# Sharing the softmax-variance statistics of the first and last attention batches between VectorE and ScalarE

A Trainium2 kernel in raw Bass, reviewed for correctness before it was run.

## The reference

~~~python
import numpy as np
import jax
import jax.numpy as jnp
def _softmax(x, axis=-1):
    return jax.nn.softmax(x, axis=axis)
def _gelu(x):
    return jax.nn.gelu(x, approximate=True)
def _silu(x):
    return jax.nn.silu(x)
def _sigmoid(x):
    return jax.nn.sigmoid(x)
def _layernorm(x, axis=-1, eps=1e-05):
    m = jnp.mean(x, axis=axis, keepdims=True)
    v = jnp.var(x, axis=axis, keepdims=True)
    return (x - m) / jnp.sqrt(v + eps)
def _scatter_add(tgt, idx, src, axis=0):
    return tgt.at[idx].add(src)
def _segment_sum(src, seg, n):
    return jax.ops.segment_sum(src, seg, n)
kernel_name = 'mk_flamingo_gated_d1_seqx_r2_7198af'
def setup_inputs(seed: int=0):
    np.random.seed(seed)
    _w = jnp.asarray
    def _rec_inputs():
        import jax
        import jax.numpy as jnp
        _rk = jax.random.key(seed)
        x = -0.0005207 + 1.001 * jax.random.normal(jax.random.fold_in(_rk, 1), (8, 512, 512), jnp.float32)
        _lenS = 512 - jax.random.randint(jax.random.fold_in(_rk, 7), (8,), 0, max(1, 512 // 4) + 1, jnp.int32)
        _lenS2 = 512 - jax.random.randint(jax.random.fold_in(_rk, 8), (8,), 0, max(1, 512 // 4) + 1, jnp.int32)
        _ctx_1024P = jax.random.normal(jax.random.fold_in(_rk, 11), (8, 16, 512), jnp.float32)
        _ctx_1024c = jax.random.dirichlet(jax.random.fold_in(_rk, 511), 0.3 * jnp.ones((16,), jnp.float32), (8, 512))
        _ctx_1024t = jnp.einsum('bsk,bkd->bsd', _ctx_1024c, _ctx_1024P)
        _ctx_1024t = _ctx_1024t * jax.lax.rsqrt(jnp.mean(jnp.square(_ctx_1024t)) + 1e-12) * 0.953939
        ctx_1024 = -0.000514642 + 1.00011 * (_ctx_1024t + 0.3 * jax.random.normal(jax.random.fold_in(_rk, 611), (8, 512, 512), jnp.float32))
        _g = jax.random.normal(jax.random.fold_in(_rk, 9001), (2, 1), jnp.float32)
        _g = jnp.sign(_g) * jnp.maximum(jnp.abs(_g), 1.0) + (_g == 0) * 1.0
        g_xattn = _g[0]
        g_ffn = _g[1]
        return (x, ctx_1024, g_xattn, g_ffn)
    x, ctx_1024, g_xattn, g_ffn = _rec_inputs()
    def _L0_xattn_setup():
        import jax, jax.numpy as jnp
        import numpy as np
        import math
        B, S, D, H = (1, 1024, 512, 16)
        DK = D // H
        DH = 64
        LOG_T_MIN = math.log(0.1)
        LOG_T_MAX = math.log(10.0)
        def _linear(x, W, b):
            return x @ W.T + b
        key = jax.random.key(seed)
        ks = jax.random.split(key, 20)
        p = 0.02
        return {'query': jax.random.normal(ks[0], (B, S, D), jnp.float32), 'key': jax.random.normal(ks[1], (B, S, D), jnp.float32), 'value': jax.random.normal(ks[2], (B, S, D), jnp.float32), 'Wq': jax.random.normal(ks[3], (D, D), jnp.float32) * p, 'bq': jax.random.normal(ks[4], (D,), jnp.float32) * p, 'Wk': jax.random.normal(ks[5], (D, D), jnp.float32) * p, 'bk': jax.random.normal(ks[6], (D,), jnp.float32) * p, 'Wv': jax.random.normal(ks[7], (D, D), jnp.float32) * p, 'bv': jax.random.normal(ks[8], (D,), jnp.float32) * p, 'Wo': jax.random.normal(ks[9], (D, D), jnp.float32) * p, 'bo': jax.random.normal(ks[10], (D,), jnp.float32) * p, 'w1': jax.random.normal(ks[11], (DH, 3), jnp.float32) * 0.3, 'b1': jax.random.normal(ks[12], (DH,), jnp.float32) * 0.1, 'w2': jax.random.normal(ks[13], (DH, DH), jnp.float32) * 0.1, 'b2': jax.random.normal(ks[14], (DH,), jnp.float32) * 0.1, 'w3': jax.random.normal(ks[15], (1, DH), jnp.float32) * 0.1, 'b3': jnp.full((1,), (LOG_T_MIN + LOG_T_MAX) / 2, jnp.float32)}
    _L0_xattn_all = _L0_xattn_setup()
    _L0_xattn_in = {k: v for k, v in _L0_xattn_all.items() if k in ('Wq', 'bq', 'Wk', 'bk', 'Wv', 'bv', 'Wo', 'bo', 'w1', 'b1', 'w2', 'b2', 'w3', 'b3')}
    del _L0_xattn_all
    def _L0_ffn_setup():
        import jax, jax.numpy as jnp
        import numpy as np
        EMBED_DIM = 512
        HIDDEN = 4 * EMBED_DIM
        BATCH, SEQ = (4, 2048)
        EPS = 1e-05
        def _quant_weight(w):
            s = jnp.clip(jnp.mean(jnp.abs(w)), EPS, None)
            wq = jnp.clip(jnp.round(w / s), -1.0, 1.0) * s
            return w + jax.lax.stop_gradient(wq - w)
        def _quant_act(x):
            scale = 127.0 / jnp.clip(jnp.max(jnp.abs(x), axis=-1, keepdims=True), EPS, None)
            xq = jnp.clip(jnp.round(x * scale), -128.0, 127.0) / scale
            return x + jax.lax.stop_gradient(xq - x)
        def _bitlinear(x, w):
            return jnp.einsum('bsi,oi->bso', _quant_act(x), _quant_weight(w))
        key = jax.random.key(seed)
        k1, k2, k3 = jax.random.split(key, 3)
        x = jax.random.normal(k1, (BATCH, SEQ, EMBED_DIM), dtype=jnp.float32)
        w1 = jax.random.normal(k2, (HIDDEN, EMBED_DIM), dtype=jnp.float32) * (1.0 / np.sqrt(EMBED_DIM))
        w2 = jax.random.normal(k3, (EMBED_DIM, HIDDEN), dtype=jnp.float32) * (1.0 / np.sqrt(HIDDEN))
        return {'x': x, 'w1': w1, 'w2': w2}
    _L0_ffn_all = _L0_ffn_setup()
    _L0_ffn_in = {k: v for k, v in _L0_ffn_all.items() if k in ('w1', 'w2')}
    del _L0_ffn_all
    return {'x': x, 'ctx_1024': ctx_1024, 'g_xattn': g_xattn, 'g_ffn': g_ffn, 'L0_xattn_Wq': _L0_xattn_in['Wq'], 'L0_xattn_bq': _L0_xattn_in['bq'], 'L0_xattn_Wk': _L0_xattn_in['Wk'], 'L0_xattn_bk': _L0_xattn_in['bk'], 'L0_xattn_Wv': _L0_xattn_in['Wv'], 'L0_xattn_bv': _L0_xattn_in['bv'], 'L0_xattn_Wo': _L0_xattn_in['Wo'], 'L0_xattn_bo': _L0_xattn_in['bo'], 'L0_xattn_w1': _L0_xattn_in['w1'], 'L0_xattn_b1': _L0_xattn_in['b1'], 'L0_xattn_w2': _L0_xattn_in['w2'], 'L0_xattn_b2': _L0_xattn_in['b2'], 'L0_xattn_w3': _L0_xattn_in['w3'], 'L0_xattn_b3': _L0_xattn_in['b3'], 'L0_ffn_w1': _L0_ffn_in['w1'], 'L0_ffn_w2': _L0_ffn_in['w2']}
def reference(x, ctx_1024, g_xattn, g_ffn, L0_xattn_Wq, L0_xattn_bq, L0_xattn_Wk, L0_xattn_bk, L0_xattn_Wv, L0_xattn_bv, L0_xattn_Wo, L0_xattn_bo, L0_xattn_w1, L0_xattn_b1, L0_xattn_w2, L0_xattn_b2, L0_xattn_w3, L0_xattn_b3, L0_ffn_w1, L0_ffn_w2):
    import jax
    import jax.numpy as jnp
    def _L0_xattn_ref(query, key, value, Wq, bq, Wk, bk, Wv, bv, Wo, bo, w1, b1, w2, b2, w3, b3):
        import jax, jax.numpy as jnp
        import numpy as np
        import math
        B, S, D, H = (1, 1024, 512, 16)
        DK = D // H
        DH = 64
        LOG_T_MIN = math.log(0.1)
        LOG_T_MAX = math.log(10.0)
        def _linear(x, W, b):
            return x @ W.T + b
        b, sq, d = query.shape
        sk = key.shape[1]
        h, dk = (H, DK)
        Q = _linear(query, Wq, bq).reshape(b, sq, h, dk).transpose(0, 2, 1, 3)
        K = _linear(key, Wk, bk).reshape(b, sk, h, dk).transpose(0, 2, 1, 3)
        V = _linear(value, Wv, bv).reshape(b, sk, h, dk).transpose(0, 2, 1, 3)
        qk = jnp.einsum('bhqd,bhkd->bhqk', Q, K)
        scores = qk / math.sqrt(dk)
        mean_sim = scores.mean(axis=(-2, -1))
        max_sim = scores.max(axis=-1).mean(axis=-1)
        probs = jax.nn.softmax(scores, axis=-1)
        entropy_proxy = jnp.var(probs, axis=-1, ddof=1).mean(axis=-1)
        feats = jnp.stack([mean_sim, max_sim, entropy_proxy], axis=-1)
        hidden = jax.nn.gelu(_linear(feats, w1, b1), approximate=False)
        hidden = jax.nn.gelu(_linear(hidden, w2, b2), approximate=False)
        log_t = jnp.clip(_linear(hidden, w3, b3), LOG_T_MIN, LOG_T_MAX)
        t = jnp.exp(log_t)[..., None]
        attn_scores = qk / (2.0 * t)
        attn = jax.nn.softmax(attn_scores, axis=-1)
        attn = jnp.nan_to_num(attn, nan=0.0)
        out = jnp.einsum('bhqk,bhkd->bhqd', attn, V)
        out = out.transpose(0, 2, 1, 3).reshape(b, sq, d)
        return _linear(out, Wo, bo)
    def _L0_ffn_ref(x, w1, w2):
        import jax, jax.numpy as jnp
        import numpy as np
        EMBED_DIM = 512
        HIDDEN = 4 * EMBED_DIM
        BATCH, SEQ = (4, 2048)
        EPS = 1e-05
        def _quant_weight(w):
            s = jnp.clip(jnp.mean(jnp.abs(w)), EPS, None)
            wq = jnp.clip(jnp.round(w / s), -1.0, 1.0) * s
            return w + jax.lax.stop_gradient(wq - w)
        def _quant_act(x):
            scale = 127.0 / jnp.clip(jnp.max(jnp.abs(x), axis=-1, keepdims=True), EPS, None)
            xq = jnp.clip(jnp.round(x * scale), -128.0, 127.0) / scale
            return x + jax.lax.stop_gradient(xq - x)
        def _bitlinear(x, w):
            return jnp.einsum('bsi,oi->bso', _quant_act(x), _quant_weight(w))
        h = jax.nn.gelu(_bitlinear(x, w1), approximate=False)
        return _bitlinear(h, w2)
    x = x + jnp.tanh(g_xattn[0]) * _L0_xattn_ref(_layernorm(x, axis=-1), ctx_1024, ctx_1024, L0_xattn_Wq, L0_xattn_bq, L0_xattn_Wk, L0_xattn_bk, L0_xattn_Wv, L0_xattn_bv, L0_xattn_Wo, L0_xattn_bo, L0_xattn_w1, L0_xattn_b1, L0_xattn_w2, L0_xattn_b2, L0_xattn_w3, L0_xattn_b3)
    x = x + jnp.tanh(g_ffn[0]) * _L0_ffn_ref(_layernorm(x, axis=-1), L0_ffn_w1, L0_ffn_w2)
    return x
_drawn_inputs = setup_inputs
def setup_inputs(seed=0):
    import zlib
    import numpy as np
    out = dict(_drawn_inputs(seed))
    spreads = {}
    factors = {'L0_xattn_Wq': 3.041,
     'L0_xattn_bq': 8.0,
     'L0_xattn_Wk': 3.024,
     'L0_xattn_bk': 8.0,
     'L0_xattn_bv': 6.191,
     'L0_xattn_bo': 3.188,
     'L0_xattn_w1': 8.0,
     'L0_xattn_b1': 8.0,
     'L0_xattn_w2': 8.0,
     'L0_xattn_b2': 8.0,
     'L0_xattn_w3': 8.0}
    for name, (base, spread) in spreads.items():
        noise = np.random.default_rng([zlib.crc32(name.encode()), seed]).standard_normal(out[name].shape)
        drawn = base * np.exp(spread * noise) if base else spread * noise
        out[name] = jnp.asarray(drawn.astype(out[name].dtype))
    for name, factor in factors.items():
        out[name] = (out[name] * factor).astype(out[name].dtype)
    return out
~~~

## The kernel before

This version passed the check below.

Parts that the change does not touch are left out, as marked.

~~~python
import math
from contextlib import ExitStack
import concourse.bass as bass
from concourse import mybir
F32 = mybir.dt.float32
F16 = mybir.dt.float16
F8 = mybir.dt.float8e4
ALU = mybir.AluOpType
ACT = mybir.ActivationFunctionType
AX = mybir.AxisListType
P = 128
B, S, D = 8, 512, 512
H, DK = 16, 32
HID = 2048
DH = 64
T = S // P
C = D // P
KC = HID // P
NB = HID // S
G4 = P // DK
EPS = 1e-5
WSCALE = 64.0
QSCALE = 1.0 / math.sqrt(DK)
LOG_T_MIN, LOG_T_MAX = math.log(0.1), math.log(10.0)
SHIFT = 3 * DK
MAGIC = float(3 * 2 ** 22 + 0x6600)
OFFSET = 1536.0
SETS = C * T
A_PLAN = (40, (2, 2, 2, 2, 1, 1, 1, 1, 1, 1, 1, 1, 2, 2, 2, 2))
A_PLAN_0 = (28, (3, 3, 3, 3, 0, 0, 0, 0, 3, 3, 3, 3, 3, 3, 3, 3))
A_HEAD = 4
A_PLAN_7 = (48, (2, 2, 2, 2, 2, 2, 2, 2, 0, 0, 0, 0, 0, 0, 0, 0))
X_ORDER = (2, 3, 0, 1)
X_STATS_AT = (8, 13)
NORM_AT = ((0, 3), (1, 0), (1, 2))
A_BANKS, E_SLOTS, E_LATE, S_LATE = 4, 3, 1, 2
EARLY = A_BANKS
assert all(sets + sum(dense) == H * T for sets, dense in (A_PLAN_0, A_PLAN, A_PLAN_7))
LINKS_NORM, LINKS_W, LINKS_M, LINKS_F = 3 * C, 6, 11, 5 * T
LOWEST = -3.0e38
BIAS_STEPS = 5
SETUP_STEPS = G4 + 6
MAGNITUDES_AT = {0: 2, 1: 3, 2: 6, 3: 4, 5: 5, 9: 7}
SCALES_AT = {4: 0, 11: 1}
TERNARY_AT = {5: 2, 7: 3, 13: 6, 14: 4, 15: 5}
POOL_CHUNKS, DVE_CHUNKS = (0, 1, 7), (2, 3, 6, 4, 5)
class Turn:
    def __init__(self, step, first):
        self.step, self.first = step, first
    def __add__(self, n):
        return Turn(self.step, self.first + n)
    def __sub__(self, n):
        return Turn(self.step, self.first - n)
    def __mul__(self, n):
        return Turn(self.step * n, self.first * n)
class Waits:
    def __init__(self, eng, stood):
        self.eng, self.stood, self.multiples, self.turn = eng, stood, {}, None
        self.value = eng.alloc_register("wait_value")
    def start_turn(self, turn):
        self.turn, self.fresh = turn, set()
    def wait_ge(self, semaphore, value):
        if not isinstance(value, Turn):
            self.eng.wait_ge(semaphore, value)
            return
        if value.step not in self.fresh:
            if value.step not in self.multiples:
                self.multiples[value.step] = self.eng.alloc_register(f"turn_times_{value.step}")
            self.eng.reg_mul(self.multiples[value.step], self.turn, value.step)
            self.fresh.add(value.step)
        self.eng.reg_add(self.value, self.multiples[value.step], value.first)
# ... lines 72 to 75 left out
def bank_uses(setup, has_p, has_b, has_a):
    def some(stage, count, present=True):
        return [(stage, k) for k in range(count)] if present else []
    uses = some("S", 2, setup == 0) + some("K", C, has_p) + some("W", T, has_b)
    if setup == 0:
# ... lines 81 to 95 left out
    uses += some(f"down{T - 1}", 1, has_b)
    return {use: n for n, use in enumerate(uses)}
USES = {-1: bank_uses(-1, True, False, False), 0: bank_uses(0, True, False, True),
        1: bank_uses(None, True, True, True), 7: bank_uses(None, False, True, True),
        8: bank_uses(None, False, True, False)}
USES_ALL = len(USES[1])
MM = 4
assert USES_ALL % MM == 0
UNUSED = -(len(USES[-1]) + len(USES[0])) % MM
STARTS = {-1: UNUSED, 0: UNUSED + len(USES[-1]), 1: UNUSED + len(USES[-1]) + len(USES[0])}
STARTS[7] = STARTS[1] + 6 * USES_ALL
STARTS[8] = STARTS[7] + len(USES[7])
def mm_use(i, stage, k=0):
    if isinstance(i, int) and not 1 <= i <= 6:
        n = STARTS[i] + USES[i][stage, k]
        return n % MM, n // MM
    n = STARTS[1] + USES[1][stage, k]
    return n % MM, (i - 1) * (USES_ALL // MM) + n // MM
def nth(b, per, k):
    return (b + 1) * per + k
class Chain:
    def __init__(self, waits, sem, per, b):
        self.waits, self.sem, self.per, self.base, self.n = waits, sem, per, nth(b, per, 0), 0
    def link(self, instruction):
        instruction.then_inc(self.sem, 1)
        self.n += 1
        self.waits.wait_ge(self.sem, self.base + self.n)
    def end(self):
        assert self.n == self.per, (self.n, self.per)
# ... lines 125 to 138 left out
def flamingo_kernel(nc, x, ctxT, g_xattn, g_ffn, WqT, bq, WkT, bk, WvT, bv, WoT, bo,
                    w1T, b1, w2T, b2, w3T, b3, f1T, f2T, out):
    with ExitStack() as ctx:
        def sb(name, shape, dt=F32):
            return ctx.enter_context(nc.sbuf_tensor(name, shape, dt))
        def sem(name):
            return ctx.enter_context(nc.semaphore(name))
# ... lines 146 to 211 left out
        zwide = sb("zwide", [P, S // DK])
        nmax = sb("nmax", [P, H, T])
        stat = sb("stat", [P, H * T, 6])
        mstep = sb("mstep", [P, 4, H * T])
        above = [mstep[:, :, :].rearrange("p k n -> p (k n)").bitcast(F16), region2[:, 0, :].bitcast(F16)[:, 0:S]]
# ... lines 217 to 234 left out
        def bank(name):
            return ctx.enter_context(nc.psum_tensor(name, [P, S], F32))
        a_ps = [bank(f"a_ps{n}") for n in range(A_BANKS)]
        b_ps = [bank(f"b_ps{n}") for n in range(2)]
        o_ps, z_ps = bank("o_ps"), bank("z_ps")
        mm_ps = b_ps + [o_ps, z_ps]
        mm_16 = [m[:, :].bitcast(F16).rearrange("p (c n) -> p c n", n=P) for m in mm_ps]
        small_in, bqk_in, ident_in = sem("small_in"), sem("bqk_in"), sem("ident_in")
        w_in = {n: sem(f"w{n}_in") for n in "kvqo"}
        c_in = [sem(f"c_in{n}") for n in range(2)]
        c_first = [sem(f"c_first{n}") for n in range(C)]
        f_in = [sem(f"f_in{n}") for n in range(8)]
        kst_ones = sem("kst_ones")
        x_first, res_in = sem("x_first"), sem("res_in")
        x_in = [sem(f"x_in{n}") for n in range(2)]
        qst_in, kst_in, mrow_in = sem("qst_in"), sem("kst_in"), sem("mrow_in")
        out_done = sem("out_done")
        stood = sem("stood")
        setup_dve, setup_tanh, w_hi_done, w_lo_done = sem("setup_dve"), sem("setup_tanh"), sem("w_hi_done"), sem("w_lo_done")
        f_abs, f_sum, f_below = sem("f_abs"), sem("f_sum"), sem("f_below")
        tern_step, tern_pool, tern_dve = sem("tern_step"), sem("tern_pool"), sem("tern_dve")
        bq_scaled = sem("bq_scaled")
        bias_in, bias_step = sem("bias_in"), sem("bias_step")
        mm_full = [sem(f"mm_full{n}") for n in range(MM)]
        mm_free = [sem(f"mm_free{n}") for n in range(MM)]
        per = {}
        def per_batch(name, events):
            s = sem(name)
            per[name] = (s, events)
            return s
        a_full = per_batch("a_full", H * T)
        a_max = per_batch("a_max", H * T)
        a_exp = per_batch("a_exp", H * T)
        a_stat = per_batch("a_stat", H * T)
        b_full = per_batch("b_full", H * T)
        b_exp = per_batch("b_exp", H * T)
        set_used = per_batch("set_used", SETS)
        o_full = per_batch("o_full", C)
        o_out = per_batch("o_out", C)
        z_out = per_batch("z_out", C)
        zrow_done = per_batch("zrow_done", C)
        y_scaled = per_batch("y_scaled", C)
        y_hi = per_batch("y_hi", C)
        y_done = per_batch("y_done", C)
        norm_link = per_batch("norm_link", LINKS_NORM)
        mv2_done = per_batch("mv2_done", 1)
        var2_eps = per_batch("var2_eps", 1)
        rstd2_done = per_batch("rstd2_done", 1)
        w_link = per_batch("w_link", LINKS_W)
        xq_done = per_batch("xq_done", T)
        p_link = per_batch("p_link", 2)
        mv1_done = per_batch("mv1_done", 2)
        var1_eps = per_batch("var1_eps", 2)
        rstd1_done = per_batch("rstd1_done", 2)
        x_norm = per_batch("x_norm", T)
        x_hi_done = per_batch("x_hi_done", T)
        x_lo_done = per_batch("x_lo_done", T)
        c_half = per_batch("c_half", C)
        c_done = per_batch("c_done", C)
        qk_done = per_batch("qk_done", 2 * C)
        qk_lo_done = per_batch("qk_lo_done", 2 * C)
        m_link = per_batch("m_link", LINKS_M)
        feat_done = per_batch("feat_done", 1)
        logt_done = per_batch("logt_done", 1)
        expt_done = per_batch("expt_done", 1)
        inv2t_done = per_batch("inv2t_done", 1)
        f_link = per_batch("f_link", LINKS_F)
        hq_done = per_batch("hq_done", T)
        def slot_of(n):
            return (n % G4) * C + n // G4
        def a_plan(i):
            return {0: A_PLAN_0, 7: A_PLAN_7}[i] if isinstance(i, int) else A_PLAN
        def dense_tiles(i, point):
            sets, dense = a_plan(i)
            first = sets + sum(dense[:point])
            return range(first, first + dense[point])
        def set_tiles(i, s):
            sets = a_plan(i)[0]
            first = sets * s // SETS
            count = sets * (s + 1) // SETS - first
            return {g: first + n for n, g in enumerate({1: (1,), 2: (0, 2), 3: (0, 1, 2)}[count])}
        block = ctx.enter_context(nc.Block())
        @block.sync
        def _(sp):
            sp_waits = Waits(sp, stood)
            def at(b):
                return b if isinstance(b, int) else sp_waits.turn * b.step + b.first
            def load_x(b, n):
                if n < 2:
# ... lines 324 to 326 left out
                t = X_ORDER[n]
                sp.dma_start(cin[:, n % 2, :], x[at(b), t * P:(t + 1) * P, :]).then_inc(x_in[n % 2], 16)
            def load_c(b, c):
                if c >= 2:
                    sp_waits.wait_ge(c_done, nth(b, C, c - 1))
                elif not (isinstance(b, int) and b == 1):
                    sp_waits.wait_ge(x_lo_done, nth(b - 1, T, 3 + c))
                else:
                    sp_waits.wait_ge(c_done, nth(0, C, c + 1))
                sp.dma_start(cin[:, c % 2, :], ctxT[at(b), c * P:(c + 1) * P, :]) \
                    .then_inc(c_in[c % 2], 16)
            def load_res(b):
                sp_waits.wait_ge(out_done, (b + 1) * 16 * T)
                sp.dma_start(xres[:, :, :], x[at(b)].rearrange("(t p) d -> p t d", p=P)).then_inc(res_in, 16)
            def stack(b, par):
                for stage, dst, s_in, first in ((stage_k, kst[par], kst_in, 0), (stage_q, qst[par], qst_in, C)):
                    if isinstance(b, int) and b == 1 and first == C:
                        sp_waits.wait_ge(tern_dve, 5)
                    if isinstance(b, int) and b == 1 and first == 0:
                        sp_waits.wait_ge(tern_pool, 2)
                    if isinstance(b, int) and b <= 1 and first == 0:
                        sp_waits.wait_ge(bias_step, 1)
                        sp.dma_start(kst[par][SHIFT:SHIFT + 1, :, :].rearrange("o h n -> o (h n)"),
# ... lines 350 to 438 left out
        SMALL_LOADS = 10 * 16
        @block.gpsimd
        def _(pool):
# ... lines 442 to 517 left out
            def from_cin(n):
                return cin[:, n % 2, :]
            def body(i, par):
                has_a, has_b, has_p = stages(i)
                first, second = (isinstance(i, int) and i == n for n in (-1, 0))
                def split_qk(n):
                    bank_n, before = mm_use(i, "K" if n < C else "Q", n % C)
# ... lines 525 to 566 left out
                        split_y(i - 1, C - 1)
                if has_b and has_p:
                    pool_waits.wait_ge(y_done, nth(i - 1, C, C))
                if has_p and not first and not second:
                    for n in range(2, T):
                        split_x(i + 1, n, from_cin)
                if has_b:
                    inverse_deviation(i - 1, mv2, mv2_done, var2_eps, rstd2, rstd2_done)
                if has_p:
                    for n in range(C, 2 * C):
                        split_qk(n)
                if second:
                    make_ternary(7)
            iterations(pool, pool_waits, body)
        @block.scalar
        def _(act):
            act_waits = Waits(act, stood)
            def weight_hi(n, name):
                act_waits.wait_ge(w_in[name], 16)
                nc.scalar.activation(w_hi[name][:, :, :].rearrange("p c n -> p (c n)"), w_from[name],
                                     ACT.Copy, scale=WSCALE).then_inc(w_hi_done, 1)
            weight_hi(0, "k")
            weight_hi(1, "q")
            def magnitudes(n):
                act_waits.wait_ge(f_in[n], 16)
                if n > 0:
                    act_waits.wait_ge(f_abs, (0, 1, 2, 3, 6, 4, 5, 7).index(n))
                nc.scalar.activation(f_abs_out, f_from[n], ACT.Abs,
                                     accum_out=wabs[:, n // 4, n % 4:n % 4 + 1]).then_inc(f_abs, 1)
            def first_exp(b, k):
                n, t = k // T, k % T
                act_waits.wait_ge(a_max, nth(b, H * T, k + 1))
                act_waits.wait_ge(a_stat, nth(b, H * T, max(0, k + 1 - E_SLOTS)))
                nc.scalar.activation(etile[:, k % E_SLOTS, :], a_ps[k % A_BANKS][:, :], ACT.Exp,
                                     bias=nmax[:, slot_of(n), t:t + 1], scale=1.0).then_inc(a_exp, 1)
            def late_exp(b, k):
                if k >= E_LATE:
                    first_exp(b, k - E_LATE)
                if k == H * T - 1:
                    for late in range(H * T - E_LATE, H * T):
                        first_exp(b, late)
            def second_exp(b, s, g):
                slot = slot_of(G4 * (s // T) + g)
                act_waits.wait_ge(b_full, nth(b, H * T, G4 * s + g + 1))
                if s == 0 and g == 0:
                    act_waits.wait_ge(inv2t_done, nth(b, 1, 1))
                if g == 0:
                    act_waits.wait_ge(set_used, nth(b, SETS, s - 1))
                nc.scalar.activation(probs[:, (s + 1) % 2, g, :], b_ps[g % 2][:, :], ACT.Exp,
                                     scale=inv2t[:, slot:slot + 1]).then_inc(b_exp, 1)
            def body(i, par):
                has_a, has_b, has_p = stages(i)
                for s in range(SETS):
                    for g in range(G4):
                        if has_b:
                            second_exp(i - 1, s, g)
                        if has_a and g - 1 in set_tiles(i, s):
                            late_exp(i, set_tiles(i, s)[g - 1])
                    if has_a and G4 - 1 in set_tiles(i, s):
                        late_exp(i, set_tiles(i, s)[G4 - 1])
                    if isinstance(i, int) and i == 0 and s in MAGNITUDES_AT:
                        magnitudes(MAGNITUDES_AT[s])
                def tiles_a(point):
                    for k in dense_tiles(i, point) if has_a else ():
                        late_exp(i, k)
                def qk_out(n, stage):
                    kq = 1 if n < C else 0
                    bank_n, before = mm_use(i, stage, n % C)
                    act_waits.wait_ge(mm_full[bank_n], before + 1)
                    if n >= 2:
                        act_waits.wait_ge(qk_lo_done, nth(i + 1, 2 * C, n - 1))
                    bias, scale = bqk[:, kq, n % C:n % C + 1], (1.0 if kq else QSCALE) / WSCALE
                    nc.scalar.activation(qk32[:, n % 2, :], mm_ps[bank_n][:, :], ACT.Identity, bias=bias, scale=scale,
                                         accum_out=qksum[1 - par][:, kq * C + n % C:kq * C + n % C + 1]) \
                        .then_inc(qk_done, 1)
                    nc.scalar.activation((stage_k if kq else stage_q)[:, 0, n % C, :], mm_ps[bank_n][:, :],
                                         ACT.Identity, bias=bias, scale=scale).then_inc(mm_free[bank_n], 1)
                if isinstance(i, int) and i == -1:
                    act_waits.wait_ge(bqk_in, 32)
                for n in range(C):
                    tiles_a(n)
# ... lines 648 to 651 left out
                def x_out():
                    for n in range(T):
                        bank_n, before = mm_use(i, "X", n)
                        t = X_ORDER[n]
                        act_waits.wait_ge(mm_full[bank_n], before + 1)
                        nc.scalar.activation(xT[:, :, :, t * P:(t + 1) * P].rearrange("p l c n -> p (l c) n"),
                                             mm_16[bank_n], ACT.Copy).then_inc(mm_free[bank_n], 1)
                def v_out():
                    for t in range(T):
                        tiles_a(C + T + t)
                        if has_p:
                            bank_n, before = mm_use(i, "V", t)
                            act_waits.wait_ge(mm_full[bank_n], before + 1)
                            nc.scalar.activation(vbuf[1 - par][:, t, :], mm_ps[bank_n][:, :], ACT.Copy,
                                                 scale=1.0 / WSCALE).then_inc(mm_free[bank_n], 1)
                first, second = (isinstance(i, int) and i == n for n in (-1, 0))
                if has_p and not second:
                    x_out()
                if first:
                    weight_hi(2, "v")
                    weight_hi(3, "o")
                    act_waits.wait_ge(bq_scaled, 1)
                else:
                    if second:
                        act_waits.wait_ge(tern_dve, 3)
                    v_out()
                if second:
                    x_out()
                for n in range(C):
# ... lines 681 to 683 left out
                    for t in range(1, T, 2) if has_b and n == 1 else ():
                        bank_n, before = mm_use(i, "xq", t)
                        act_waits.wait_ge(mm_full[bank_n], before + 1)
                        nc.scalar.activation(xqT[:, :, t * P:(t + 1) * P], mm_16[bank_n][:, 0:C, :], ACT.Copy,
                                             bias=-OFFSET).then_inc(mm_free[bank_n], 1)
                if first:
                    magnitudes(0)
                    magnitudes(1)
                    v_out()
                    act_waits.wait_ge(small_in, SMALL_LOADS)
                    nc.scalar.activation(tg[:, :], gates[:, :], ACT.Tanh).then_inc(setup_tanh, 1)
                def mlp(n, hid):
                    bank_n, before = mm_use(i, "M", n + 1)
                    act_waits.wait_ge(mm_full[bank_n], before + 1)
                    nc.scalar.activation(hid[:, :], mm_ps[bank_n][0:DH, 0:H], ACT.Gelu,
                                         bias=b12[:, n:n + 1]).then_inc(mm_free[bank_n], 1)
                def gelus(t):
                    if t >= 2:
                        act_waits.wait_ge(hq_done, nth(i - 1, T, t - 1))
                    if t == 1 and has_p:
                        act_waits.wait_ge(kst_in, (i + 2) * 16 * 3 * G4)
                    for n in range(NB):
                        bank_n, before = mm_use(i, f"up{t}", n)
                        act_waits.wait_ge(mm_full[bank_n], before + 1)
                        nc.scalar.activation(hbuf[t % 2][:, n * S:(n + 1) * S], mm_ps[bank_n][:, :],
                                             ACT.Gelu, scale=xmax[:, 3, t:t + 1]).then_inc(mm_free[bank_n], 1)
                def hidden_out(t):
                    if t == 0 and has_p:
                        act_waits.wait_ge(qk_lo_done, nth(i + 1, 2 * C, 2 * C))
                    if t == 1 and has_p:
                        act_waits.wait_ge(qst_in, (i + 2) * 16 * 3 * G4)
                    bank_n, before = mm_use(i, f"turn{t}", 0)
                    act_waits.wait_ge(mm_full[bank_n], before + 1)
                    nc.scalar.activation(hT[t % 2][:, 0:KC // 2, :], mm_16[bank_n], ACT.Copy, bias=-OFFSET) \
                        .then_inc(mm_free[bank_n], 1)
                if has_b:
                    gelus(0)
                    gelus(1)
                for t in range(T):
# ... lines 723 to 726 left out
                    if has_a and t == 0:
                        bank_n, before = mm_use(i, "M", 0)
                        act_waits.wait_ge(mm_full[bank_n], before + 1)
                        nc.scalar.activation(mrow[:, :], mm_ps[bank_n][0:H * T, 0:P], ACT.Copy) \
                            .then_inc(mm_free[bank_n], 1)
                        mlp(0, hid1)
                    if has_a and t == 1:
                        mlp(1, hid2)
                if has_a:
                    act_waits.wait_ge(logt_done, nth(i, 1, 1))
                    nc.scalar.activation(expt[:, :], logt[:, :], ACT.Exp, scale=-1.0).then_inc(expt_done, 1)
            iterations(act, act_waits, body)
        @block.vector
        def _(dve):
            dve_waits = Waits(dve, stood)
            vec = nc.vector
            dve_waits.wait_ge(ident_in, 7)
            for g in range(G4):
                vec.memset(qmask[g * DK:(g + 1) * DK, g:g + 1], 1.0).then_inc(setup_dve, 1)
            for c in range(C):
                chunk = (cin if c < 2 else etile)[:, c % 2, :]
                dve_waits.wait_ge(c_first[c], 16)
                vec.tensor_copy(c_hi[:, c, :], chunk).then_inc(c_half, 1)
                dve_waits.wait_ge(c_half, nth(0, C, c + 1))
                vec.tensor_tensor(c_lo[:, c, :], chunk, c_hi[:, c, :], ALU.subtract).then_inc(c_done, 1)
            def weight_lo(n, name):
                dve_waits.wait_ge(w_hi_done, n + 1)
                vec.scalar_tensor_tensor(out=w_lo[name][:, :, :].rearrange("p c n -> p (c n)"),
                                         in0=w_from[name], scalar=WSCALE,
                                         in1=w_hi[name][:, :, :].rearrange("p c n -> p (c n)"),
                                         op0=ALU.mult, op1=ALU.subtract).then_inc(w_lo_done, 1)
            def row_max(b, k):
                dve_waits.wait_ge(a_full, nth(b, H * T, k + 1))
                vec.tensor_reduce(nmax[:, slot_of(k // T), k % T:k % T + 1], a_ps[k % A_BANKS][:, :], AX.X,
                                  ALU.max, negate=True).then_inc(a_max, 1)
            def row_stat(b, k):
                dve_waits.wait_ge(a_exp, nth(b, H * T, k + 1))
                vec.bn_stats(stat[:, slot_of(k // T) * T + k % T, :], etile[:, k % E_SLOTS, :]).then_inc(a_stat, 1)
            def tile_a(b, k, looked=False):
                if not looked:
                    row_max(b, k)
                if k >= S_LATE:
                    row_stat(b, k - S_LATE)
            def normalise(b, G, part):
                c = Chain(dve_waits, norm_link, LINKS_NORM, b)
                c.n = 3 * G
                z_own = zrow.rearrange("p (j c) -> p j c", c=DK)[:, :, 0]
                if part == 0:
                    dve_waits.wait_ge(o_full, nth(b, C, G + 1))
                    dve_waits.wait_ge(y_done, nth(b, C, G))
                    vec.tensor_scalar(y32, o_ps[:, :], LOWEST, None, ALU.max).then_inc(o_out, 1)
                elif part == 1:
                    dve_waits.wait_ge(set_used, nth(b, SETS, T * (G + 1)))
                    vec.transpose(zrow, z_ps[:, :]).then_inc(z_out, 1)
                    dve_waits.wait_ge(z_out, nth(b, C, G + 1))
                    c.link(vec.tensor_scalar(zwide[:, :], z_own, 1e-30, None, ALU.max))
                    c.link(vec.reciprocal(zwide[:, :], zwide[:, :]))
                    c.link(vec.scalar_tensor_tensor(out=zinv[:, :], in0=z_own, scalar=0.0, in1=zwide[:, :],
                                                    op0=ALU.is_ge, op1=ALU.mult))
                else:
                    vec.transpose(zrow, zinv[:, :].unsqueeze(2).broadcast_to([P, S // DK, DK])) \
                        .then_inc(zrow_done, 1)
            def features(b, par):
                c = Chain(dve_waits, m_link, LINKS_M, b)
                dve_waits.wait_ge(a_stat, nth(b, H * T, H * T))
                total, diff, square, inv = (mstep[:, k, :] for k in range(4))
                c.link(vec.tensor_tensor(total, stat[:, :, 1], stat[:, :, 4], ALU.add))
                c.link(vec.tensor_tensor(diff, stat[:, :, 1], stat[:, :, 4], ALU.subtract))
                c.link(vec.tensor_tensor(diff, diff, diff, ALU.mult))
                c.link(vec.tensor_tensor(square, stat[:, :, 2], stat[:, :, 5], ALU.add))
                c.link(vec.scalar_tensor_tensor(out=square, in0=diff, scalar=S / 4.0, in1=square,
                                                op0=ALU.mult, op1=ALU.add))
                c.link(vec.tensor_tensor(total, total, total, ALU.mult))
                c.link(vec.reciprocal(inv, total))
                c.link(vec.tensor_tensor(square, square, inv, ALU.mult))
                c.link(vec.tensor_tensor(qkprod[:, :], qksum[par][:, 0:C], qksum[par][:, C:2 * C], ALU.mult))
                c.link(vec.tensor_tensor(feat[:, 0, :].rearrange("p (g c) -> p g c", g=G4),
                                         qkprod[:, :].unsqueeze(1).broadcast_to([P, G4, C]),
                                         qmask[:, :].unsqueeze(2).broadcast_to([P, G4, C]), ALU.mult))
                c.link(vec.tensor_reduce(feat[:, 1, :], nmax[:, :, :], AX.X, ALU.add))
                vec.tensor_reduce(feat[:, 2, :], square.rearrange("p (h t) -> p h t", t=T), AX.X, ALU.add) \
                    .then_inc(feat_done, 1)
                c.end()
            def residual_stat(i, t):
                bank_n, before = mm_use(i, "W", t)
                dve_waits.wait_ge(mm_free[bank_n], before + 1)
                return vec.bn_stats(st6[:, t, :], xres[:, t, :])
            def norm_residual(b, c):
                dve_waits.wait_ge(mv2_done, nth(b, 1, 1))
# ... lines 816 to 838 left out
            def stat_first_x():
                dve_waits.wait_ge(x_first, 16)
                for t in range(T):
                    ins = vec.bn_stats(st6[:, t, :], xin[:, t, :])
                ins.then_inc(p_link, 2)
                dve_waits.wait_ge(p_link, nth(0, 2, 2))
# ... lines 845 to 936 left out
            def make_ternary(n):
                order = DVE_CHUNKS.index(n)
                k, w = n // 4, f_from[n]
                dst = f1[:, n, :] if n < 4 else f2[:, 4 * (n - 4):4 * (n - 3), :].rearrange("p k n -> p (k n)")
# ... lines 941 to 968 left out
            def body(i, par):
                has_a, has_b, has_p = stages(i)
                second = isinstance(i, int) and i == 0
                for s in range(SETS):
                    for g in range(G4):
                        if has_a and g in set_tiles(i, s):
                            tile_a(i, set_tiles(i, s)[g], has_b and set_tiles(i, s)[g] < EARLY)
                        if has_b and (s % T, g) in NORM_AT and s >= T:
                            normalise(i - 1, s // T - 1, NORM_AT.index((s % T, g)))
                    if has_p and has_b and s in X_STATS_AT:
                        stat_x(i + 1, X_STATS_AT.index(s))
                    if second and s in SCALES_AT:
                        ternary_scale(SCALES_AT[s])
# ... lines 982 to 990 left out
                    tiles_a(n)
                    if has_b and n == 0:
                        normalise(i - 1, C - 1, 2)
                    if second and n % 2 == 0:
                        stat_x(1, n // 2)
                if has_b:
                    c = Chain(dve_waits, w_link, LINKS_W, i - 1)
                for t in range(T):
                    tiles_a(C + t)
                    if has_b:
                        residual(i, t)
                        if t > 0:
                            residual_stat(i, t - 1)
                if has_b:
                    c.link(residual_stat(i, T - 1))
                    dve_waits.stand()
                    for t in range(T):
                        ins = vec.bn_aggr(mv2[:, t, :], st6[:, t, :])
                    ins.then_inc(mv2_done, 1)
                for t in range(T):
                    tiles_a(C + T + t)
                    if has_b and t == 0:
                        norm_residual(i - 1, c)
                    if has_b and t == 1:
                        quantise_x(i - 1, c)
                for n in range(C):
                    tiles_a(C + 2 * T + n)
                    if has_b and n == 1:
                        turned_xq(i)
                for late in range(H * T - S_LATE, H * T) if has_a else ():
                    row_stat(i, late)
                if second:
                    dve_waits.wait_ge(tern_pool, 2)
                if has_a:
                    features(i, par)
                if has_b:
                    scale_h(i, 0)
                    quantise_h(i, 0)
                for t in range(T):
                    if has_b:
                        if t + 1 < T:
                            scale_h(i, t + 1)
                            quantise_h(i, t + 1)
                        turned_h(i, t, has_p)
                        if t == T - 1 and has_a:
                            divisor(i)
                            early_max(i + 1, (0, 1))
                        if t > 0:
                            result(i, t - 1)
                    if has_a and t == 2:
                        temperature(i)
                if has_a and not has_b:
                    divisor(i)
                    early_max(i + 1, (0, 1))
                if has_a:
                    early_max(i + 1, (2, 3))
                if has_b:
                    result(i, T - 1)
            iterations(dve, dve_waits, body)
        @block.tensor
        def _(pe):
            pe_waits = Waits(pe, stood)
            mat = nc.tensor.matmul
            def take(i, stage, k=0):
                bank_n, before = mm_use(i, stage, k)
                if not (isinstance(before, int) and before == 0):
                    pe_waits.wait_ge(mm_free[bank_n], before)
                return bank_n
            def drained(i, stage, k=0):
                bank_n, before = mm_use(i, stage, k)
                pe_waits.wait_ge(mm_free[bank_n], before + 1)
            def split_product(bank_n, left, right, tiles=(), bias=None):
                tiles = list(tiles)
                if tiles:
# ... lines 1065 to 1067 left out
                for n, (c, l, r) in enumerate(pairs):
                    if n in places:
                        places[n]()
                    ins = mat(mm_ps[bank_n][:, :], left[l](c), right[r](c),
                              start=(c, l, r) == pairs[0], stop=bias is None and (c, l, r) == pairs[-1])
                if bias is not None:
                    ins = mat(mm_ps[bank_n][:, :], ones16[:, :], bias16[:, bias, :], start=False, stop=True)
                ins.then_inc(mm_full[bank_n], 1)
            def rested(i, has_p, banks):
# ... lines 1077 to 1084 left out
            def score_a(b, par, k):
                slot, t = slot_of(k // T), k % T
                pe_waits.wait_ge(a_exp, nth(b, H * T, k + 1 - A_BANKS))
                mat(a_ps[k % A_BANKS][:, :], qst[par][0:SHIFT, slot, t * P:(t + 1) * P], kst[par][0:SHIFT, slot, :],
                    start=True, stop=True).then_inc(a_full, 1)
            def score_b(b, par, s, g):
                slot, k = slot_of(G4 * (s // T) + g), s % T
                pe_waits.wait_ge(b_exp, nth(b, H * T, G4 * s + g - 1))
                mat(b_ps[g % 2][:, :], kst[par][0:SHIFT + 1, slot, k * P:(k + 1) * P],
# ... lines 1094 to 1312 left out
def kernel(x, ctx_1024, g_xattn, g_ffn, L0_xattn_Wq, L0_xattn_bq, L0_xattn_Wk, L0_xattn_bk, L0_xattn_Wv,
# ... lines 1314 to 1334 left out
    aps = {n: nc.dram_tensor(f"in_{n}_dram", a.shape, mybir.dt.from_np(a.dtype), kind="ExternalInput").ap()
           for n, a in ins.items()}
    out = nc.dram_tensor("out_0_dram", (B, S, D), F32, kind="ExternalOutput").ap()
# ... lines 1338 to 1341 left out
~~~

## The change

In batches 0 and 7 VectorE is the busier engine, so for 16 of the 64 score tiles in each the change drops `bn_stats` and lets ScalarE gather the statistics. The Exp writes its row sum through `accum_out`, and an in-place `Square` of the same `etile` slot writes the sum of squares. Before `features`, `stats_by_act` rewrites these two sums into the mean and M2 fields that `bn_stats` would have left, so the later arithmetic stays the same. The preceding `bn_stats` raises `a_stat` by `covered`, so the per-batch count stays at 64.

~~~diff
--- before.py
+++ after.py
@@ -34,8 +34,11 @@
 X_STATS_AT = (8, 13)
 NORM_AT = ((0, 3), (1, 0), (1, 2))
 A_BANKS, E_SLOTS, E_LATE, S_LATE = 4, 3, 1, 2
 EARLY = A_BANKS
+def by_act(i, k):
+    return isinstance(i, int) and (i == 0 and k % T == T - 1 or i == 7 and k >= A_PLAN_7[0])
+BY_ACT = {i: sum(by_act(i, k) for k in range(H * T)) for i in (0, 7)}
 assert all(sets + sum(dense) == H * T for sets, dense in (A_PLAN_0, A_PLAN, A_PLAN_7))
 LINKS_NORM, LINKS_W, LINKS_M, LINKS_F = 3 * C, 6, 11, 5 * T
 LOWEST = -3.0e38
 BIAS_STEPS = 5
@@ -265,8 +268,9 @@
         a_full = per_batch("a_full", H * T)
         a_max = per_batch("a_max", H * T)
         a_exp = per_batch("a_exp", H * T)
         a_stat = per_batch("a_stat", H * T)
+        squared, act_link = sem("squared"), sem("act_link")
         b_full = per_batch("b_full", H * T)
         b_exp = per_batch("b_exp", H * T)
         set_used = per_batch("set_used", SETS)
         o_full = per_batch("o_full", C)
@@ -596,16 +600,28 @@
             def first_exp(b, k):
                 n, t = k // T, k % T
                 act_waits.wait_ge(a_max, nth(b, H * T, k + 1))
                 act_waits.wait_ge(a_stat, nth(b, H * T, max(0, k + 1 - E_SLOTS)))
+                at = slot_of(n) * T + t
                 nc.scalar.activation(etile[:, k % E_SLOTS, :], a_ps[k % A_BANKS][:, :], ACT.Exp,
-                                     bias=nmax[:, slot_of(n), t:t + 1], scale=1.0).then_inc(a_exp, 1)
+                                     bias=nmax[:, slot_of(n), t:t + 1], scale=1.0,
+                                     accum_out=stat[:, at, 1:2] if by_act(b, k) else None).then_inc(a_exp, 1)
+            def square(b, k):
+                at = slot_of(k // T) * T + k % T
+                act_waits.wait_ge(a_exp, nth(b, H * T, k + 1))
+                nc.scalar.activation(etile[:, k % E_SLOTS, :], etile[:, k % E_SLOTS, :], ACT.Square,
+                                     accum_out=stat[:, at, 2:3]).then_inc(squared, 1)
             def late_exp(b, k):
                 if k >= E_LATE:
                     first_exp(b, k - E_LATE)
+                if k > E_LATE and by_act(b, k - E_LATE - 1):
+                    square(b, k - E_LATE - 1)
                 if k == H * T - 1:
                     for late in range(H * T - E_LATE, H * T):
                         first_exp(b, late)
+                    for late in range(H * T - E_LATE - 1, H * T):
+                        if by_act(b, late):
+                            square(b, late)
             def second_exp(b, s, g):
                 slot = slot_of(G4 * (s // T) + g)
                 act_waits.wait_ge(b_full, nth(b, H * T, G4 * s + g + 1))
                 if s == 0 and g == 0:
@@ -759,10 +775,27 @@
                 dve_waits.wait_ge(a_full, nth(b, H * T, k + 1))
                 vec.tensor_reduce(nmax[:, slot_of(k // T), k % T:k % T + 1], a_ps[k % A_BANKS][:, :], AX.X,
                                   ALU.max, negate=True).then_inc(a_max, 1)
             def row_stat(b, k):
+                if by_act(b, k):
+                    return
+                covered = 1
+                while k + covered < H * T and by_act(b, k + covered):
+                    covered += 1
                 dve_waits.wait_ge(a_exp, nth(b, H * T, k + 1))
-                vec.bn_stats(stat[:, slot_of(k // T) * T + k % T, :], etile[:, k % E_SLOTS, :]).then_inc(a_stat, 1)
+                vec.bn_stats(stat[:, slot_of(k // T) * T + k % T, :], etile[:, k % E_SLOTS, :]).then_inc(a_stat, covered)
+            def stats_by_act(i):
+                by_tile = stat[:, :, :].rearrange("p (h t) f -> p h t f", t=T)
+                own = by_tile[:, :, T - 1, :] if i == 0 else by_tile[:, C - 1::C, :, :]
+                mean, squares, mean_too, rest = (own[:, :, f] if i == 0 else own[:, :, :, f] for f in (1, 2, 4, 5))
+                before = 2 * (0, 7).index(i)
+                dve_waits.wait_ge(squared, sum(BY_ACT[n] for n in (0, 7) if n <= i))
+                vec.tensor_scalar(mean, mean, 1.0 / S, None, ALU.mult).then_inc(act_link, 1)
+                dve_waits.wait_ge(act_link, before + 1)
+                vec.tensor_copy(mean_too, mean)
+                vec.scalar_tensor_tensor(out=rest, in0=mean, scalar=-float(S), in1=mean,
+                                         op0=ALU.mult, op1=ALU.mult).then_inc(act_link, 1)
+                dve_waits.wait_ge(act_link, before + 2)
             def tile_a(b, k, looked=False):
                 if not looked:
                     row_max(b, k)
                 if k >= S_LATE:
@@ -1020,8 +1053,10 @@
                 for late in range(H * T - S_LATE, H * T) if has_a else ():
                     row_stat(i, late)
                 if second:
                     dve_waits.wait_ge(tern_pool, 2)
+                if has_a and isinstance(i, int):
+                    stats_by_act(i)
                 if has_a:
                     features(i, par)
                 if has_b:
                     scale_h(i, 0)
~~~

## The check

The check is the build for the chip, then a run in the instruction-level simulator with its race detector on. The run must end, and the outputs must be finite and agree with the reference within bounds. The ways it can end:

A. it passes
B. a data race: two accesses to the same memory (SBUF, PSUM or DRAM) that nothing orders, a PSUM bank conflict among them
C. a semaphore race: a wait that different increments can meet, or an increment or clear that is not ordered with a wait and can change what the wait sees
D. deadlock or hang: instructions wait on each other for ever, whether the build finds the cycle, the simulator stops, or the run times out
E. NaN or inf turns up in an output or on the way
F. wrong values: finite, but they differ from the reference by more than the check allows
G. a read of memory that was never written or still holds another tile's data, or an access out of bounds
H. the build refuses the kernel: no space, an operand or instruction that the hardware rules do not allow, or a check of the builder such as low-precision accumulation
I. the chip stops the program with an error

## The review, before the run

**Tile selection and layout: safe.** `by_act` takes k % 4 == 3 in batch 0 and k >= 48 in batch 7, which is 16 tiles each. In batch 0 this is t = 3 of every slot, matching `by_tile[:, :, T - 1, :]`. In batch 7, n = 12..15 gives slots 3, 7, 11, 15, matching `C - 1::C`. Batches 1 to 6 carry a `Turn`, so `by_act` is false there.

**Counts: safe.**
- In batch 0, `a_stat` rises by 1, 1, 2 per four tiles, reaching 64.
- In batch 7, `row_stat(47)` adds 17, so 47 + 17 = 64.
- `late_exp` squares tile k - 2 from k = 2 on. The tail does 62 and 63, so every chosen tile is squared once.
- `squared` reaches 16, then 32, as the DVE wait asks. `act_link` runs 1, 2, then 3, 4.

**Deadlock: none found.** `square` waits only for an Exp already issued on its own engine. VectorE already waited for the late Exps, and the last squares directly follow them.

**`stat` ownership: safe.**
- ACT writes fields 1 and 2, and DVE reads them after `squared`. In-order completion covers the Exp sums as well.
- The copy and the `rest` write are both covered by the final `act_link` wait.
- Batch 7's ACT writes come after batch 6's `features`, through `a_max`.

**Numerics: safe.** With equal means, `diff` is 0 and `total` is 2·mean. `square` becomes Σe² − S·mean². The scores spread widely, so fp32 cancellation is mild.

**`etile` slots read by `bn_stats`: safe.** exp(5) needs `a_stat` ≥ 3, which only `row_stat(2)` supplies. exp(50) needs 48, which only `row_stat(47)` supplies.

**`etile` slots rewritten by `square`: least trust.** There are three slots. `square(k)` reads and writes slot k % 3, and `first_exp(k + 3)` writes it again. Previously the `a_stat` wait in `first_exp` proved that slot finished. For a ScalarE tile that count now arrives early, from the preceding `bn_stats`, and says nothing about the square. No ACT instruction waits on `squared`.

In batch 7 the ACT order is exp(49), square(48), exp(50), square(49), exp(51), square(50). exp(51) overwrites slot 0, which square(48) reads and writes. The orderings available to exp(51) are:
- `a_stat` ≥ 49, already met by `row_stat(47)` jumping to 64. That implies only exp(47).
- `a_max` ≥ 52, from `row_max(51)`, after `score_a(51)`. The matmul waits for `a_exp` ≥ 48, again only exp(47).
- square(49), just ahead, waits for exp(49), which was issued before square(48).

The first later wait that implies square(48) is done belongs to square(50), which waits for exp(50). It is issued after exp(51).

Batch 0 has the same shape: exp(4), square(3), exp(5), exp(6). exp(6) reuses slot 0 with `a_stat` ≥ 4 met by `row_stat(2)`.

Across batches it is closed: the first Exp of batch 1 waits for an `early_max` that follows DVE's wait on `squared`.

Program order on one engine is thus the only ordering for a write after write. On ScalarE the kernel does not rely on that elsewhere: `magnitudes` waits on `f_abs` for its own earlier ACT instructions, apparently only to protect rewriting `f_abs_out`. The Trainium skill's VectorE page likewise says that issue order alone does not make a same-engine read-after-write safe. In-order execution would probably keep the values correct, but a detector that demands a semaphore would report this pair. The fix is a wait on `squared` before the Exp that reuses the slot.

**Build:** the strided AP slices, `accum_out=None` and an increment of 17 look acceptable. `Square` and the `accum_out` form raise no visible objection.

A 31%, B 54%, C 3%, D 2%, E 1%, F 3%, G 2%, H 3%, I 1%.

Forecast: B.

## The result

The version failed with a data race.

~~~text
RaceCondition: Single-core race (core 0)
WRITE(etile) without proper synchronization with prior op WRITE(etile) which is Activation instruction #40, but this WRITE is only synchronized with Activation instructions through #38.
Prior Instruction I-1168 : ACT Activation wait:S[a_exp]>=68 out=[dt.float32@etile_set:[[1536, 128], [1, 512]], dt.float32@stat_set+20:[[384, 128], [1, 1]]] in=[dt.float32@etile_set:[[1536, 128], [1, 512]], 0, 1, 0] func=ActivationFunctionType.Square  update:S[squared]++1
Current Instruction I-1177 : ACT Activation wait:S[a_stat]>=68 out=[dt.float32@etile_set:[[1536, 128], [1, 512]]] in=[dt.float32@a_ps2_set:[[512, 128], [1, 512]], dt.float32@nmax_set+18:[[64, 128], [1, 1]], 1, 0] func=ActivationFunctionType.Exp  update:S[a_exp]++1
~~~

## The repair

A later version passed the same check. Against the failing version:

~~~diff
--- before.py
+++ after.py
@@ -595,22 +595,26 @@
                 act_waits.wait_ge(f_in[n], 16)
                 if n > 0:
                     act_waits.wait_ge(f_abs, (0, 1, 2, 3, 6, 4, 5, 7).index(n))
                 nc.scalar.activation(f_abs_out, f_from[n], ACT.Abs,
                                      accum_out=wabs[:, n // 4, n % 4:n % 4 + 1]).then_inc(f_abs, 1)
             def first_exp(b, k):
                 n, t = k // T, k % T
                 act_waits.wait_ge(a_max, nth(b, H * T, k + 1))
                 act_waits.wait_ge(a_stat, nth(b, H * T, max(0, k + 1 - E_SLOTS)))
+                if k >= E_SLOTS and by_act(b, k - E_SLOTS):
+                    act_waits.wait_ge(squared, squares_by(b, k - E_SLOTS))
                 at = slot_of(n) * T + t
                 nc.scalar.activation(etile[:, k % E_SLOTS, :], a_ps[k % A_BANKS][:, :], ACT.Exp,
                                      bias=nmax[:, slot_of(n), t:t + 1], scale=1.0,
                                      accum_out=stat[:, at, 1:2] if by_act(b, k) else None).then_inc(a_exp, 1)
+            def squares_by(b, k):
+                return (BY_ACT[0] if b == 7 else 0) + sum(by_act(b, n) for n in range(k + 1))
             def square(b, k):
                 at = slot_of(k // T) * T + k % T
                 act_waits.wait_ge(a_exp, nth(b, H * T, k + 1))
                 nc.scalar.activation(etile[:, k % E_SLOTS, :], etile[:, k % E_SLOTS, :], ACT.Square,
                                      accum_out=stat[:, at, 2:3]).then_inc(squared, 1)
             def late_exp(b, k):
                 if k >= E_LATE:
                     first_exp(b, k - E_LATE)
                 if k > E_LATE and by_act(b, k - E_LATE - 1):
~~~

## Which parts matter

Each of these was run through the same check:

- only the part of the repair at lines 608 to 608 (from `def square(b, k):`) of the failing version: failed with a data race, as before

## Why

**The fault.** Before the change, every Exp that reused an `etile` slot was ordered behind that slot's last reader. `first_exp` waits on `a_stat` for `k + 1 - E_SLOTS`, and each count came from the `bn_stats` that had read the older tile. The change gives some tiles to ScalarE. For these, `row_stat` returns at once, and the preceding `bn_stats` pays their count early with `.then_inc(a_stat, covered)`. The slot is now last read and rewritten by `square`, which raises only `squared`. The `a_stat` wait thus no longer proves that the slot is free, and no ScalarE instruction waits on `squared`.

**Decoding the message.** In batch 0 the count base is `nth(0, 64, 0)` = 64.
- The prior instruction is the Square waiting for `a_exp` ≥ 68, so k + 1 = 4 and k = 3. Its accumulator is `stat_set+20` = 3·6 + 2, field 2 of entry 3, which agrees.
- The current instruction is the Exp waiting for `a_stat` ≥ 68, so k − 2 = 4 and k = 6. It reads `a_ps2` (6 % 4) and `nmax_set+18` (slot 4, t = 2), which agrees.
- Both tiles use slot 0: 3 % 3 = 6 % 3 = 0.

**How exp(6) gets past.** `row_stat(0)`, `row_stat(1)` and `row_stat(2)` raise `a_stat` by 1, 1 and 2, reaching 68. That implies only exp(2). The `a_max` wait leads to `score_a(6)`, which needs `a_exp` ≥ 64 + 3, again exp(2).

The order on ScalarE follows from `set_tiles` and `MAGNITUDES_AT`. Steps s = 2, 3, 4 hold tiles (3, 4), (5, 6), (7), each Exp runs one tile late, and iteration 0 has no `second_exp`. That gives exp(3), `magnitudes(6)`, exp(4), square(3), exp(5), `magnitudes(4)`, exp(6).

Within this stretch, the waits passed before exp(6) reach as follows:
- square(3) waits for exp(3).
- `magnitudes(4)` waits for `f_abs` ≥ 5, which implies `magnitudes(6)`.

If square(3) is #40 and the numbers are consecutive, `magnitudes(6)` is #38. This is exactly the "through #38" of the message. Nothing reaches #40.

**The repair.** The added wait `act_waits.wait_ge(squared, squares_by(b, k - E_SLOTS))` removes the fault. It applies when the tile that last held the slot was squared by ScalarE. For exp(6) the value is 1. Squares are issued in tile order, so 1 means square(3) has completed. For exp(51) in batch 7 it is 16 + 1 = 17, which means square(48). Each such square is issued before the Exp that waits for it, so no deadlock arises.

`squares_by` only computes that value. Line 608 is where its definition goes in; the run of that part alone failed as before, since a helper that nobody calls emits nothing. The wait without the helper was not run, and it could not build.

This is a cure rather than a silencing: the semaphore is raised on completion of the instruction that last touches the slot. `covered`, `stats_by_act` and the two-field accumulation are unchanged in the repair and had no other fault that the check could see.

**Not settled.** The tool reported one pair. That batch 7's pairs, such as square(48) and exp(51), would also be reported is likely from the printed code, parts of which are left out, but was not seen separately.

## On a chip

Harm on a chip is not shown. The skill pages call ScalarE's queue strict FIFO, and at least two other ScalarE instructions stand between the square and the reusing Exp in the pairs counted out here. The staleness measured on the VectorE page is a same-engine read after write between consecutive instructions, not this write after write, so the page does not settle the case.

## The review in hindsight

The forecast was right, and so was the pair. The deciding step was to ask what each wait of the reusing Exp proves after `covered` pays early, with the finding "No ACT instruction waits on `squared`". The review named exp(6) against square(3) in batch 0, which is the reported pair.

It took the kernel's own `f_abs` wait in `magnitudes` as a sign that the checker wants a semaphore even within one engine. That reading held.

One small flaw: the batch 0 order "exp(4), square(3), exp(5), exp(6)" leaves out `magnitudes(4)`, which stands between exp(5) and exp(6) and carries a wait of its own. It had to be checked before calling program order the only ordering. Its `f_abs` ≥ 5 reaches no further than `magnitudes(6)`, issued before square(3), so the conclusion stands. The review also worked batch 7 out at length and batch 0 only briefly, although batch 0 comes first in the run.

## What to carry to other kernels

When a reader of a rotating buffer moves to another engine, list every wait that the slot's next writer makes and ask which instruction each one now proves finished. A count paid early to keep totals right can satisfy the old wait without proving anything about the new reader. The race detector used here did not take ScalarE's program order as ordering between these two writes. Where the slot's last user or its next writer is a compute instruction on ScalarE, VectorE or GpSimd, the next writer needs a wait that can be met only after the slot's last user has finished, for example on that user's own semaphore or through another engine that waited on it, or, where both are such instructions on one engine, an explicit drain between them.
